# A change to a kernel

A Trainium2 kernel in Tile for eight cores. Each change is traced through the code before it is run; then its result is given, and at the end why.

## The inputs

From the reference program:

~~~python
kernel_name = 'mk_conv_preact_d2_conv_nchw256_r2_2fc7af'
~~~

The reference program's inputs, by name, type and shape, before any split over the cores:

~~~text
x: bfloat16 [4, 128, 48, 48]
L0_conv_w_offset: bfloat16 [27, 128, 3, 3]
L0_conv_b_offset: bfloat16 [27]
L0_conv_w_conv: bfloat16 [128, 128, 3, 3]
L0_conv_b_conv: bfloat16 [128]
L0_conv_gamma: bfloat16 [128]
L0_conv_beta: bfloat16 [128]
L1_conv_weight: bfloat16 [128, 128, 3, 3]
L1_conv_bias: bfloat16 [128]
~~~

## The kernel

This version passes the check below.

~~~python
import contextlib
import ml_dtypes
import numpy as np
import concourse.bass as bass
from concourse import mybir
from concourse.libnrt import PhysicalAddress, get_dma_mask_from_physical, logical_to_physical_core_id
BF = mybir.dt.bfloat16
F32 = mybir.dt.float32
ACT = mybir.ActivationFunctionType
ALU = mybir.AluOpType
ALL8 = [list(range(8))]
def input_shard_spec():
    return {"x": (("core_a", "core_b"), None, None, None)}
def V(ap, off, dims):
    return bass.AP(ap.tensor, ap.offset + off, [list(ap.ap[0])] + [list(d) for d in dims])
H = W = 48
HW = H * W
PR, PC = 30, 56
NP = 24 * 48
NF = 4
FC = NP // NF
def kernel(tc, ins, outs):
    nc = tc.nc
    x, out = ins["x"], outs[0]
    p = np.arange(128)
    pr, pc = (p % 32) // 8, p % 8
    by = np.zeros((128, 10, 10), np.float32)
    bx = np.zeros((128, 10, 16), np.float32)
    for k in range(9):
        by[:, k] = (pr + k // 3 + 2)[:, None] - np.arange(10)[None]
        bx[:, k] = (pc + k % 3 + 3)[:, None] - np.arange(16)[None]
    GRP, GRP2, SELB, SELG, ONE, EPS, CB, NCST = 260, 388, 516, 518, 526, 654, 656, 676
    NDVE, NACT = 1536, 768
    cst = np.zeros((128, NCST), np.float32)
    cst[:, :100] = by.reshape(128, 100)
    cst[:, 100:260] = bx.reshape(128, 160)
    same = (p[:, None] // 4 == p[None] // 4).astype(np.float32)
    cst[:, GRP:GRP + 128] = same * (0.25 * NDVE / HW)
    cst[:, GRP2:GRP2 + 128] = same * (0.25 / HW)
    for r in range(16):
        cst[r, SELB + r % 2] = (-1.0 if r % 2 == 0 else 1.0) / 8.0
        cst[r, SELG + 2 * (r // 4) + r % 2] = (-1.0 if r % 2 == 0 else 1.0) / 2.0
    cst[16, SELB + 1] = 1.0
    cst[16, SELG + 1 : SELG + 8 : 2] = 1.0
    cst[0, ONE:ONE + 128] = 1.0
    cst[0, EPS + 1] = 1e-5
    cst[:, CB:CB + 8] = (pr + 2)[:, None] - np.arange(8)[None]
    cst[:, CB + 8:CB + 20] = (pc + 2)[:, None] - np.arange(12)[None]
    c_f = nc.inline_tensor(cst, "cst_f32")
    far = np.zeros((128, 291), np.float32)
    gy, gx = p // 32 % 2, p // 64
    for j in range(81):
        b, k, tx = j // 27, j % 27 // 3, j % 3
        far[:, j] = 8 * b + 4 * gy + pr + k // 3 - 1
        far[:, 81 + j] = far[:, j] + 24
        far[:, 162 + j] = 16 * tx + 8 * gx + pc + k % 3 - 1
    far[:, 243:291] = np.arange(48)
    c_far = nc.inline_tensor(far, "cst_far")
    c_os = nc.inline_tensor((p[:, None] % 32 == np.arange(27)[None]).astype(ml_dtypes.bfloat16), "cst_os")
    c_id = nc.inline_tensor(np.eye(128).astype(ml_dtypes.bfloat16), "cst_id")
    c_gf = nc.inline_tensor(np.concatenate([np.eye(128), same * 0.25], 1).astype(np.float32), "cst_gf")
    with (
        tc.sbuf_pool(name="const", bufs=1) as cp,
        tc.sbuf_pool(name="work", bufs=2) as wp,
        tc.psum_pool(name="pg", bufs=3) as pgp,
        tc.psum_pool(name="ms", bufs=2) as pp,
        contextlib.ExitStack() as stack,
        tc.manual_schedule(engines={mybir.EngineType.PE, mybir.EngineType.Activation, mybir.EngineType.DVE, mybir.EngineType.Pool}),
    ):
        def ps(dt=F32):
            return pp.tile([128, 512 if dt == F32 else 1024], dt, name="ms", tag="ms")
        pid_v = nc.vector.partition_id()
        half_v, img_v = pid_v % 2, pid_v // 2
        pid_p = nc.gpsimd.partition_id()
        half_p = pid_p % 2
        xr = cp.tile([128, HW], BF, name="xr")
        xd = x[:, :, :, :].rearrange("b c h w -> (b c) (h w)")
        nc.sync.dma_start(out=xr[:, 0:1024], in_=xd[:, 0:1024])
        nc.scalar.dma_start(out=xr[:, NDVE:HW], in_=xd[:, NDVE:HW])
        nc.sync.dma_start(out=xr[:, 1024:NDVE], in_=xd[:, 1024:NDVE])
        cf = cp.tile([128, NCST], F32, name="cf")
        nc.scalar.dma_start(out=cf[:], in_=c_f[:, :])
        won = cp.tile([27, 1152], BF, name="won")
        nc.sync.dma_start(out=won[:], in_=ins["L0_conv_w_offset"][:, :, :, :].rearrange("o c a b -> o (c a b)"))
        osel = cp.tile([128, 27], BF, name="osel")
        nc.sync.dma_start(out=osel[:], in_=c_os[:, :])
        ident = cp.tile([128, 128], BF, name="ident")
        nc.sync.dma_start(out=ident[:], in_=c_id[:, :])
        boff = cp.tile([32, 1], BF, name="boff")
        nc.sync.dma_start(out=boff[0:27, :], in_=ins["L0_conv_b_offset"][:].unsqueeze(1))
        wcn = cp.tile([128, 1152], BF, name="wcn")
        nc.sync.dma_start(out=wcn[:], in_=ins["L0_conv_w_conv"][:, :, :, :].rearrange("o c a b -> o (c a b)"))
        w1n = cp.tile([128, 1152], BF, name="w1n")
        nc.sync.dma_start(out=w1n[:], in_=ins["L1_conv_weight"][:, :, :, :].rearrange("o c a b -> o (c a b)"))
        vecs = cp.tile([128, 3], BF, name="vecs")
        for i, n in enumerate(("L0_conv_gamma", "L0_conv_beta", "L1_conv_bias")):
            nc.sync.dma_start(out=vecs[:, i : i + 1], in_=ins[n][:].unsqueeze(1))
        gf = cp.tile([128, 256], F32, name="gf")
        nc.sync.dma_start(out=gf[:], in_=c_gf[:, :])
        sums = wp.tile([128, 2], F32, name="sums")
        bo = cp.tile([128, 1], F32, name="bo")
        nc.gpsimd.memset(bo[:], 0.0)
        warm = wp.tile([128, 1], F32, name="warm")
        nc.scalar.activation(warm[:], bo[:], ACT.Sigmoid)
        mhalf = cp.tile([128, 1], F32, name="mhalf")
        nc.gpsimd.memset(mhalf[:], -0.5)
        zero = cp.tile([128, 512], BF, name="zero")
        nc.gpsimd.memzero(zero[:])
        def keep_warm(n):
            t = pgp.tile([128, 1024], F32, name="pg")
            for _ in range(n):
                nc.tensor.matmul(t[:, 0:512], zero[:, 0:128], zero[:], start=True, stop=True)
        keep_warm(6)
        swb = [cp.tile([128, 2880], BF, name=f"swb{i}") for i in range(2)]
        nc.vector.memset(swb[0][:].bitcast(F32), 0.0)
        xh = cp.tile([128, PR, PC], BF, name="xh")
        nc.gpsimd.memzero(xh[:])
        woT = cp.tile([128, 9, 32], BF, name="woT")
        nc.gpsimd.memzero(woT[:])
        nc.gpsimd.memset(swb[1][:].bitcast(F32), 0.0)
        xn2 = cp.tile([128, 26 * 50], BF, name="xn2")
        nc.gpsimd.memzero(xn2[:])
        nc.gpsimd.tensor_copy(bo[0:27, :], boff[0:27, :])
        def rsqrt_chain(t, tag):
            gm = cp.tile([128, 4], F32, name="gm" + tag)
            nc.vector.tensor_copy(gm[:, 0:2], t[:, 0:2])
            nc.vector.scalar_tensor_tensor(gm[:, 2:3], gm[:, 0:1], gm[:, 0:1], gm[:, 1:2], op0=ALU.mult, op1=ALU.subtract, reverse1=True)
            nc.gpsimd.tensor_tensor(gm[:, 3:4], gm[:, 2:3], mhalf[:], op=ALU.pow)
            return gm
        t = ps()
        nc.tensor.matmul(t[:, 0:2], cf[0:1, ONE:ONE + 128], cf[0:1, EPS:EPS + 2], start=True, stop=False)
        st1 = wp.tile([128, 3, 6], F32, name="st1")
        for i in range(3):
            nc.vector.bn_stats(st1[:, i, :], xr[:, i * 512 : i * 512 + 512])
        junk = wp.tile([128, NACT], BF, name="junk")
        nc.scalar.activation(junk[:], xr[:, NDVE:HW], ACT.Identity, accum_out=sums[:, 0:1])
        nc.scalar.activation(junk[:], xr[:, NDVE:HW], ACT.Square, accum_out=sums[:, 1:2])
        pid_s = nc.scalar.partition_id()
        half_s, img_s = pid_s % 2, pid_s // 2
        mv = wp.tile([128, 2], F32, name="mv")
        nc.vector.bn_aggr(mv[:], st1[:].rearrange("p a b -> p (a b)"))
        nc.vector.scalar_tensor_tensor(mv[:, 1:2], mv[:, 0:1], mv[:, 0:1], mv[:, 1:2], op0=ALU.mult, op1=ALU.add)
        nc.tensor.matmul(t[:, 0:2], cf[:, GRP2:GRP2 + 128], sums[:], start=False, stop=False)
        nc.tensor.matmul(t[:, 0:2], cf[:, GRP:GRP + 128], mv[:], start=False, stop=True)
        tw = ps(BF)
        for k in range(9):
            nc.tensor.transpose(tw[:, k * 32 : k * 32 + 27], V(won[:], k, [[9, 128]]), ident[:27, :27])
        nc.scalar.copy(woT[:, :, 0:27], V(tw[:], 0, [[32, 9], [1, 27]]))
        gm1 = gm = rsqrt_chain(t, "1")
        nc.vector.tensor_scalar(
            xh[:, bass.ds(3 - 3 * half_v, 27), 4:52],
            xr[:, bass.ds(half_v * (21 * 48), 27 * 48)].rearrange("p (r c) -> p r c", c=48),
            gm[:, 0:1], gm[:, 3:4], ALU.subtract, ALU.mult)
        def wtrans(dst, src):
            t = pgp.tile([128, 2048], BF, name="pg")
            for k in range(9):
                nc.tensor.transpose(t[:, k * 128 : k * 128 + 128], V(src[:], k, [[9, 128]]), ident[:])
            nc.scalar.copy(dst[:].rearrange("p a b -> p (a b)"), t[:, 0:1152])
        wcT = cp.tile([128, 9, 128], BF, name="wcT")
        w1T = cp.tile([128, 9, 128], BF, name="w1T")
        wtrans(wcT, wcn)
        xl = cp.tile([128, NP], BF, name="xl")
        xe = cp.tile([128, 48], BF, name="xe")
        o_my = cp.tile([128, NP], BF, name="o_my")
        ost = cp.tile([128, 4, 6], F32, name="ost")
        edge = cp.tile([128, 96], BF, name="edge")
        edges = cp.tile([128, 8 * 96], BF, name="edges")
        smine = cp.tile([2, 128], F32, name="smine")
        smine2 = cp.tile([2, 128], F32, name="smine2")
        f_all = [cp.tile([128, 8, FC], BF, name=f"f_all{i}") for i in range(NF)]
        o4, o4s, om, a, h, hm, mk, cols, xw, xp, xT, sT, pg, po = ({} for _ in range(14))
        oms = cp.tile([128, 9 * 27], F32, name="oms")
        mk0 = cp.tile([128, 10], BF, name="mk0")
        nc.gpsimd.memset(mk0[:], 0.0)
        def off_conv(b):
            o4[b] = ps() if b == 0 else pgp.tile([128, 1024], F32, name="pg")
            for rnd in range(3):
                for j, ks in enumerate(((0, 1, 2), (3, 4), (5, 6), (7, 8))):
                    if rnd < len(ks):
                        k = ks[rnd]
                        ky, kx = k // 3, k % 3
                        nc.tensor.matmul(
                            o4[b][32 * j : 32 * j + 32, 0:384], woT[:, k, :],
                            V(xh[:], (8 * b + ky + 2) * PC + kx + 3, [[8, 6], [PC, 8], [1, 8]]),
                            start=(rnd == 0), stop=(rnd == len(ks) - 1), tile_position=(0, 32 * j))
        def off_evac(b, t0, t1):
            o4s[b, t0] = wp.tile([128, 384], BF, name="o4s")
            nc.scalar.activation(o4s[b, t0][:, 0 : (t1 - t0) * 128], o4[b][:, t0 * 128 : t1 * 128], ACT.Identity, bias=bo[:])
        def off_sum(b, t0, t1):
            om[b, t0] = ps()
            for i in range(t1 - t0):
                nc.tensor.matmul(om[b, t0][:, i * 27 : i * 27 + 27], o4s[b, t0][:, i * 128 : i * 128 + 128], osel[:], start=True, stop=True)
        def off_out(b, t0, t1):
            nc.scalar.copy(oms[:, (3 * b + t0) * 27 : (3 * b + t1) * 27], om[b, t0][:, 0 : (t1 - t0) * 27])
        def last_in():
            a[4] = wp.tile([128, 260], F32, name="a0", bufs=1)
            nc.gpsimd.tensor_tensor(V(a[4][:], 0, [[20, 5], [2, 10], [1, 2]]), V(oms[:], 216, [[4, 5], [0, 10], [2, 2]]),
                                    V(cf[:], 0, [[20, 5], [1, 10], [10, 2]]), op=ALU.add)
            nc.gpsimd.tensor_tensor(V(a[4][:], 100, [[32, 5], [2, 16], [1, 2]]), V(oms[:], 217, [[4, 5], [0, 16], [2, 2]]),
                                    V(cf[:], 100, [[32, 5], [1, 16], [16, 2]]), op=ALU.add)
        def last_abs():
            nc.scalar.activation(mk0[:, 0:9], oms[:, 234:243], ACT.Sigmoid)
            nc.scalar.activation(a[4][:], a[4][:], ACT.Abs)
        def last_hats():
            h[4] = wp.tile([128, 260], BF, name="h0", bufs=1)
            nc.vector.tensor_scalar(h[4][:], a[4][:], 1.0, 0.0, ALU.subtract, ALU.min)
        def last_mask():
            hm[4] = wp.tile([128, 100], BF, name="hm0", bufs=1)
            nc.gpsimd.tensor_tensor(V(hm[4][:], 0, [[20, 5], [2, 10], [1, 2]]), V(h[4][:], 0, [[20, 5], [2, 10], [1, 2]]),
                                    V(mk0[:], 0, [[2, 5], [0, 10], [1, 2]]), op=ALU.mult)
        def last_weights():
            sw = wp.tile([128, 1600], BF, name="sw0", bufs=1)
            nc.vector.tensor_tensor(
                V(sw[:], 0, [[320, 5], [32, 10], [2, 16], [1, 2]]),
                V(hm[4][:], 0, [[20, 5], [2, 10], [0, 16], [1, 2]]),
                V(h[4][:], 100, [[32, 5], [0, 10], [2, 16], [1, 2]]), op=ALU.mult)
            sT[4] = wp.tile([128, 800], F32, name="sT0", bufs=1)
            nc.vector.transpose(sT[4][:], sw[:].bitcast(F32))
        def pair_in(q, e, src, o):
            a[q] = wp.tile([128, 360], F32, name="a", bufs=4)
            e.tensor_tensor(V(a[q][:], 0, [[16, 9], [2, 8], [1, 2]]), V(src, o, [[2, 9], [0, 8], [27, 2]]),
                            V(cf[:], CB, [[0, 9], [1, 8], [0, 2]]), op=ALU.add)
            e.tensor_tensor(V(a[q][:], 144, [[24, 9], [2, 12], [1, 2]]), V(src, o + 1, [[2, 9], [0, 12], [27, 2]]),
                            V(cf[:], CB + 8, [[0, 9], [1, 12], [0, 2]]), op=ALU.add)
        def pair_abs(q, src, o):
            nc.scalar.activation(a[q][:], a[q][:], ACT.Abs)
            mk[q] = wp.tile([128, 18], BF, name="mk")
            nc.scalar.activation(V(mk[q][:], 0, [[2, 9], [1, 2]]), V(src, o + 18, [[1, 9], [27, 2]]), ACT.Sigmoid)
        def pair_hats(q):
            h[q] = wp.tile([128, 360], BF, name="h")
            nc.vector.tensor_scalar(h[q][:], a[q][:], 1.0, 0.0, ALU.subtract, ALU.min)
        def pair_mask(q, e):
            hm[q] = wp.tile([128, 144], BF, name="hm")
            e.tensor_tensor(V(hm[q][:], 0, [[16, 9], [2, 8], [1, 2]]), V(h[q][:], 0, [[16, 9], [2, 8], [1, 2]]),
                            V(mk[q][:], 0, [[2, 9], [0, 8], [1, 2]]), op=ALU.mult)
        def pair_weights(q):
            sw = swb[q % 2]
            for ky in range(3):
                nc.vector.tensor_tensor(
                    V(sw[:], ky * 992 + 2, [[322, 3], [32, 8], [2, 12], [1, 2]]),
                    V(hm[q][:], ky * 48, [[16, 3], [2, 8], [0, 12], [1, 2]]),
                    V(h[q][:], 144 + ky * 72, [[24, 3], [0, 8], [2, 12], [1, 2]]), op=ALU.mult)
        def pair_trans(q, kys):
            if 0 in kys:
                sT[q] = wp.tile([128, 1440], F32, name="sT")
            for ky in kys:
                r0, nr = ((0, 8), (0, 10), (2, 8))[ky]
                view = [[160, 3], [1, nr * 16]]
                nc.vector.transpose(V(sT[q][:], ky * 480 + r0 * 16, view), V(swb[q % 2][:].bitcast(F32), ky * 480 + r0 * 16, view))
        def windows(n):
            b, tx = divmod(n, 3)
            xw[n] = wp.tile([128, 640], BF, name="xw", bufs=9)
            for gx in range(2):
                nc.gpsimd.tensor_copy(
                    V(xw[n][:], gx * 64, [[128, 5], [32, 2], [16, 2], [1, 16]]),
                    V(xh[:], 8 * b * PC + 16 * tx + 8 * gx, [[2 * PC, 5], [4 * PC, 2], [PC, 2], [1, 16]]))
        def xtrans(n):
            xp[n] = ps(BF)
            for jb in range(5):
                nc.tensor.transpose(xp[n][:, jb * 128 : jb * 128 + 128], xw[n][:, jb * 128 : jb * 128 + 128], ident[:])
        def xt_evac(n, e):
            xT[n] = wp.tile([128, 5, 128], BF, name="xT", bufs=6)
            (nc.scalar.copy if e is nc.scalar else e.tensor_copy)(xT[n][:].rearrange("p a b -> p (a b)"), xp[n][:, 0:640])
        def sample(n):
            pg[n] = [pgp.tile([128, 1024], F32, name="pg") for _ in range(2)]
            sb = sT[n // 2][:].bitcast(BF)
            for jb in range(5) if n == 8 else (1, 2, 3, 0, 4):
                for g in range(4):
                    sg, o = sb[32 * g : 32 * g + 32, :], (g % 2) * 512
                    if n == 8:
                        lo, hi, mov = 0, 320, V(sg, jb * 64, [[320, 5], [1, 64]])
                    else:
                        k0, k1 = (3 if jb == 4 else 0), (6 if jb == 0 else 9)
                        lo, hi = k0 * 32, k1 * 32
                        mov = V(sg, k0 * 320 + jb * 64 + n % 2, [[320, k1 - k0], [2, 32]])
                    nc.tensor.matmul(pg[n][g // 2][:, o + lo : o + hi], xT[n][32 * g : 32 * g + 32, jb, :], mov,
                                     start=(jb == (0 if n == 8 else 1)), stop=(jb == 4), tile_position=(32 * g, 0))
        def evac(n, *engines):
            b, tx = divmod(n, 3)
            if tx == 0:
                cols[b] = wp.tile([128, 10, 384], BF, name="cols")
            for i, e in enumerate(engines):
                if n == 8:
                    dst = V(cols[b][:], tx * 128 + i * 64, [[32, 2], [768, 5], [384, 2], [1, 32]])
                    src = V(pg[n][i][:], 0, [[512, 2], [64, 5], [1, 2], [2, 32]])
                else:
                    dst = V(cols[b][:], tx * 128 + i * 64, [[32, 2], [384, 9], [1, 32]])
                    src = V(pg[n][i][:], 0, [[512, 2], [32, 9], [1, 32]])
                (nc.vector.tensor_copy if e is nc.vector else nc.scalar.copy)(dst, src)
        def conv(b, t0, t1, into=None):
            po[b, t0] = ps() if into is None else po[into]
            o = 0 if into is None else (t0 - into[1]) * 128
            for k in range(9):
                nc.tensor.matmul(po[b, t0][:, o : o + (t1 - t0) * 128], wcT[:, k, :], cols[b][:, k, t0 * 128 : t1 * 128], start=(k == 0), stop=(k == 8))
        def conv_evac(b, t0, t1):
            nc.scalar.copy(V(o_my[:], b * 384 + t0 * 16, [[8, 2 * (t1 - t0)], [48, 8], [1, 8]]),
                           V(po[b, t0][:], 0, [[64, 2 * (t1 - t0)], [8, 8], [1, 8]]))
        act, dve = nc.scalar, nc.vector
        windows(0)
        windows(1)
        off_conv(0)
        off_evac(0, 0, 2)
        off_conv(1)
        off_sum(0, 0, 2)
        off_evac(0, 2, 3)
        pair_in(0, dve, om[0, 0][:], 0)
        off_evac(1, 0, 3)
        pair_abs(0, om[0, 0][:], 0)
        off_out(0, 0, 2)
        off_sum(0, 2, 3)
        off_out(0, 2, 3)
        off_sum(1, 0, 3)
        off_out(1, 0, 3)
        windows(2)
        windows(3)
        xtrans(0)
        off_conv(2)
        xt_evac(0, dve)
        pair_hats(0)
        pair_mask(0, dve)
        pair_in(1, nc.gpsimd, oms[:], 54)
        off_evac(2, 0, 3)
        pair_weights(0)
        xtrans(1)
        xt_evac(1, act)
        pair_abs(1, oms[:], 54)
        pair_trans(0, (0, 1))
        off_sum(2, 0, 3)
        off_out(2, 0, 3)
        pair_hats(1)
        pair_mask(1, nc.gpsimd)
        pair_in(2, nc.gpsimd, oms[:], 108)
        windows(4)
        windows(5)
        pair_trans(0, (2,))
        sall = cp.tile([17, 128], F32, name="sall")
        sall2 = cp.tile([17, 128], F32, name="sall2")
        vf = cp.tile([128, 3], F32, name="vf")
        sel2 = cp.tile([17, 2], F32, name="sel2")
        reach = wp.tile([128, 1], F32, name="reach")
        top = wp.tile([1, 1], F32, name="top")
        flag = wp.tile([1, 1], mybir.dt.int32, name="flag")
        for q in range(4):
            A, B = 2 * q, 2 * q + 1
            sample(A)
            if q == 3:
                conv(1, 0, 3)
            evac(A, act, act)
            if A + 2 < 9:
                xtrans(A + 2)
            if q < 2:
                pair_abs(q + 2, oms[:], 54 * (q + 2))
            if q == 2:
                last_abs()
                conv_evac(0, 0, 3)
            if A + 2 < 9:
                xt_evac(A + 2, act)
            if q < 3:
                pair_weights(q + 1)
            sample(B)
            if B + 2 < 9:
                xtrans(B + 2)
            evac(B, act, act if q < 3 else dve)
            if q == 1:
                conv(0, 0, 3)
                nc.vector.tensor_reduce(reach[:], V(oms[:], 0, [[27, 9], [1, 18]]), axis=mybir.AxisListType.XY, op=ALU.max, apply_absolute_value=True)
            if q < 3:
                pair_trans(q + 1, (0, 1))
            if q < 2:
                pair_hats(q + 2)
                pair_mask(q + 2, nc.gpsimd)
            if q == 2:
                last_hats()
                last_mask()
            if q < 3:
                pair_trans(q + 1, (2,))
            if q == 0:
                pair_in(3, nc.gpsimd, oms[:], 162)
                windows(6)
                windows(7)
            if q == 1:
                last_in()
                windows(8)
                nc.gpsimd.memset(sall[:], 1e-5)
                nc.gpsimd.memset(sall2[:], 1e-5)
                nc.gpsimd.tensor_copy(vf[:], vecs[:])
            if B + 2 < 9:
                xt_evac(B + 2, dve)
            if q == 2:
                nc.vector.bn_stats(ost[:, 0, :], po[0, 0][:, 0:384])
                t = ps()
                nc.tensor.transpose(t[0:1, 0:128], reach[:], gf[:, 0:128])
                nc.vector.tensor_reduce(top[:], t[0:1, 0:128], axis=mybir.AxisListType.X, op=ALU.max)
                nc.vector.tensor_scalar(flag[:], top[:], 2.0, None, ALU.is_gt)
                nc.gpsimd.tensor_copy(xl[:], xr[:, bass.ds(half_p * NP, NP)])
                nc.gpsimd.tensor_copy(xe[:], xr[:, bass.ds(NP - half_p * 48, 48)])
                cc = stack.enter_context(tc.collective(replica_groups=ALL8, shared_outs=[edges[:], sall[0:16, :], sall2[0:16, :]] + [f[:] for f in f_all], sems=7))
                last_weights()
                nc.vector.tensor_copy(sel2[:], cf[0:17, bass.ds(img_v * 2 + SELG, 2)])
        sample(8)
        far_off = nc.values_load(flag[:], min_val=0, max_val=1)
        conv_evac(1, 0, 3)
        conv(2, 0, 2)
        evac(8, dve, act)
        nc.vector.bn_stats(ost[:, 1, :], po[1, 0][:, 0:384])
        nc.vector.bn_stats(ost[:, 2, :], po[2, 0][:, 0:256])
        conv(2, 2, 3)
        conv_evac(2, 0, 2)
        nc.vector.bn_stats(ost[:, 3, :], po[2, 2][:, 0:128])
        conv_evac(2, 2, 3)
        with tc.If(far_off > 0):
            with (
                tc.sbuf_pool(name="far", bufs=1) as fp,
                tc.sbuf_pool(name="far2", bufs=2) as fp2,
            ):
                ft = fp.tile([128, 291], F32, name="ft")
                nc.sync.dma_start(out=ft[:], in_=c_far[:, :])
                xf = fp.tile([128, HW], BF, name="xf")
                nc.vector.tensor_scalar(xf[:], xr[:], gm1[:, 0:1], gm1[:, 3:4], ALU.subtract, ALU.mult)
                xfT = fp.tile([128, 18, 128], BF, name="xfT")
                for i in range(18):
                    t = ps(BF)
                    nc.tensor.transpose(t[:, 0:128], xf[:, i * 128 : i * 128 + 128], ident[:])
                    nc.vector.tensor_copy(xfT[:, i, :], t[:, 0:128])
                pos = fp.tile([128, 3, 81], F32, name="pos")
                def picked(o, step):
                    return V(oms[:], o, [[81, 3], [step, 9], [27, 3]])
                base = fp.tile([128, 81], F32, name="base")
                nc.vector.tensor_copy(base[:], ft[:, bass.ds(half_v * 81, 81)])
                shape = [[27, 3], [3, 9], [1, 3]]
                nc.vector.tensor_tensor(V(pos[:], 0, shape), picked(0, 2), V(base[:], 0, shape), op=ALU.add)
                nc.vector.tensor_tensor(V(pos[:], 81, shape), picked(1, 2), V(ft[:], 162, shape), op=ALU.add)
                nc.scalar.activation(V(pos[:], 162, shape), picked(18, 1), ACT.Sigmoid)
                fcols = fp.tile([128, 81 * 128], BF, name="fcols")
                with tc.For_i(0, 81) as j:
                    ah = fp2.tile([128, 96], F32, name="ah")
                    nc.vector.tensor_scalar(ah[:, 0:48], ft[:, 243:291], pos[:, 0, bass.ds(j, 1)], None, ALU.subtract)
                    nc.vector.tensor_scalar(ah[:, 48:96], ft[:, 243:291], pos[:, 1, bass.ds(j, 1)], None, ALU.subtract)
                    nc.scalar.activation(ah[:], ah[:], ACT.Abs)
                    hh = fp2.tile([128, 96], BF, name="hh")
                    nc.scalar.activation(hh[:], ah[:], ACT.Relu, bias=1.0, scale=-1.0)
                    nc.vector.tensor_scalar(hh[:, 0:48], hh[:, 0:48], pos[:, 2, bass.ds(j, 1)], None, ALU.mult)
                    fw = fp2.tile([128, HW], BF, name="fw")
                    nc.vector.tensor_tensor(fw[:].rearrange("p (r c) -> p r c", c=48), V(hh[:], 0, [[1, 48], [0, 48]]),
                                            V(hh[:], 48, [[0, 48], [1, 48]]), op=ALU.mult)
                    fwT = fp2.tile([128, 18, 128], BF, name="fwT")
                    for u, v in ((0, 8), (8, 16), (16, 18)):
                        t = ps(BF)
                        for i in range(u, v):
                            nc.tensor.transpose(t[:, (i - u) * 128 : (i - u) * 128 + 128], fw[:, i * 128 : i * 128 + 128], ident[:])
                        nc.vector.tensor_copy(fwT[:, u:v, :], V(t[:], 0, [[128, v - u], [1, 128]]))
                    t = ps()
                    for i in range(18):
                        nc.tensor.matmul(t[:, 0:128], xfT[:, i, :], fwT[:, i, :], start=(i == 0), stop=(i == 17))
                    nc.vector.tensor_copy(fcols[:, bass.ds(j * 128, 128)], t[:, 0:128])
                for b in range(3):
                    t = ps()
                    for k in range(9):
                        nc.tensor.matmul(t[:, 0:384], wcT[:, k, :], fcols[:, (b * 9 + k) * 384 : (b * 9 + k) * 384 + 384], start=(k == 0), stop=(k == 8))
                    nc.vector.tensor_copy(V(o_my[:], b * 384, [[8, 6], [48, 8], [1, 8]]), V(t[:], 0, [[64, 6], [8, 8], [1, 8]]))
                for i, (u, v) in enumerate(((0, 384), (384, 768), (768, 1024), (1024, 1152))):
                    nc.vector.bn_stats(ost[:, i, :], o_my[:, u:v])
        nc.gpsimd.tensor_copy(V(edge[:], 0, [[48, 2], [1, 48]]), V(o_my[:], 0, [[23 * 48, 2], [1, 48]]))
        omv = wp.tile([128, 2], F32, name="omv")
        nc.vector.bn_aggr(omv[:], ost[:].rearrange("p a b -> p (a b)"))
        nc.vector.scalar_tensor_tensor(omv[:, 1:2], omv[:, 0:1], omv[:, 0:1], omv[:, 1:2], op0=ALU.mult, op1=ALU.add)
        t = ps()
        nc.tensor.transpose(t[0:2, 0:128], omv[:], gf[:, 0:128])
        nc.vector.tensor_copy(smine[:], t[0:2, 0:128])
        i0 = cc.remote_dma_broadcast_einops(sall[0:16, :], smine[:], remote_sem=cc.sems[0], repeat="R p f -> S (R p) f")
        i1 = cc.remote_dma_broadcast_einops(edges[:].rearrange("p (r f) -> p r f", r=8), edge[:], remote_sem=cc.sems[1], repeat="R p f -> S p R f")
        wtrans(w1T, w1n)
        cc.wait_inc(cc.sems[0], i0, acquire=[sall[:]])
        cc.wait_inc(cc.sems[1], i1, acquire=[edges[:]])
        t = ps()
        nc.tensor.matmul(t[:, 0:2], sall[:], cf[0:17, SELB:SELB + 2], start=True, stop=True)
        keep_warm(10)
        gm = rsqrt_chain(t, "b")
        ab = wp.tile([128, 2], F32, name="ab")
        nc.vector.tensor_tensor(ab[:, 0:1], gm[:, 3:4], vf[:, 0:1], op=ALU.mult)
        nc.vector.scalar_tensor_tensor(ab[:, 1:2], gm[:, 0:1], ab[:, 0:1], vf[:, 1:2], op0=ALU.mult, op1=ALU.add)
        y1 = cp.tile([128, NP], BF, name="y1")
        x1 = cp.tile([128, NP], BF, name="x1")
        st2 = wp.tile([128, 3, 6], F32, name="st2")
        for i in range(3):
            s = slice(i * 384, i * 384 + 384)
            if i == 0:
                nc.vector.tensor_scalar(y1[:, s], o_my[:, s], ab[:, 0:1], ab[:, 1:2], ALU.mult, ALU.add)
                nc.vector.scalar_tensor_tensor(x1[:, s], y1[:, s], 0.0, xl[:, s], op0=ALU.max, op1=ALU.add)
            else:
                nc.scalar.activation(y1[:, s], o_my[:, s], ACT.Relu, bias=ab[:, 1:2], scale=ab[:, 0:1])
                nc.vector.tensor_tensor(x1[:, s], y1[:, s], xl[:, s], op=ALU.add)
            nc.vector.bn_stats(st2[:, i, :], x1[:, s])
        mv = wp.tile([128, 2], F32, name="mv2")
        nc.vector.bn_aggr(mv[:], st2[:].rearrange("p a b -> p (a b)"))
        nc.vector.scalar_tensor_tensor(mv[:, 1:2], mv[:, 0:1], mv[:, 0:1], mv[:, 1:2], op0=ALU.mult, op1=ALU.add)
        t = ps()
        nc.tensor.matmul(t[0:2, 0:128], mv[:], gf[:, 128:256], start=True, stop=True)
        keep_warm(3)
        nc.vector.tensor_copy(smine2[:], t[0:2, 0:128])
        i0 = cc.remote_dma_broadcast_einops(sall2[0:16, :], smine2[:], remote_sem=cc.sems[2], repeat="R p f -> S (R p) f")
        cc.wait_inc(cc.sems[2], i0, acquire=[sall2[:]])
        ye = wp.tile([128, 48], BF, name="ye")
        nc.scalar.activation(ye[:], edges[:, bass.ds(img_s * 192 + 96 - half_s * 48, 48)], ACT.Relu, bias=ab[:, 1:2], scale=ab[:, 0:1])
        nc.gpsimd.tensor_tensor(ye[:], ye[:], xe[:], op=ALU.add)
        t = ps()
        nc.tensor.matmul(t[:, 0:2], sall2[:], sel2[:], start=True, stop=True)
        keep_warm(6)
        gm = rsqrt_chain(t, "2")
        nc.vector.tensor_scalar(V(xn2[:], 51, [[50, 24], [1, 48]]), V(x1[:], 0, [[48, 24], [1, 48]]), gm[:, 0:1], gm[:, 3:4], ALU.add, ALU.mult)
        nc.vector.tensor_scalar(xn2[:, bass.ds(25 * 50 + 1 - half_v * 1250, 48)], ye[:], gm[:, 0:1], gm[:, 3:4], ALU.add, ALU.mult)
        for i in range(NF):
            t = ps()
            for k in range(9):
                ky, kx = k // 3, k % 3
                nc.tensor.matmul(t[:, 0:FC], w1T[:, k, :], V(xn2[:], (i * (24 // NF) + ky) * 50 + kx, [[50, 24 // NF], [1, 48]]),
                                 start=(k == 0), stop=(k == 8))
            nc.vector.scalar_tensor_tensor(f_all[i][:, 0, :], t[:, 0:FC], vf[:, 2:3], x1[:, i * FC : i * FC + FC], op0=ALU.add, op1=ALU.add)
        od = out[:, :, :, :].rearrange("b c h w -> c b (h w)").rearrange("c b (s i f) -> c b s i f", s=2, i=NF)
        for arm in tc.SwitchCoreId([mybir.EngineType.Pool, mybir.EngineType.SP, mybir.EngineType.Activation]):
            rank = arm.logical % 8
            chip = [logical_to_physical_core_id(arm.logical - rank + r, arm.node_id_4, trn_type="TRN2") for r in range(8)]
            masks = [get_dma_mask_from_physical(c, chip[0]) for c in chip]
            for i in range(NF):
                if rank == 0:
                    cc.wait_inc(cc.sems[3 + i], sum(m.bit_count() for m in masks[1:]), acquire=[f_all[i][:]])
                    for s in range(2):
                        (nc.scalar if s else nc.sync).dma_start(
                            out=od[:, :, s, i, :], in_=f_all[i][:].rearrange("p (b s) f -> p b s f", b=4)[:, :, s, :])
                else:
                    to = PhysicalAddress.from_phys(chip[0], node_id=arm.node_id_4)
                    cc.remote_dma(f_all[i][:, rank, :], f_all[i][:, 0, :], remote_sem=cc.sems[3 + i],
                                  pid=to.pnc, routing_id=to.rid, dma_engine_mask=masks[rank])
~~~

## The check

Each version is built for the chip and then run in the instruction-level simulator with its race detector on. The run must end, and the outputs must be finite and agree with the reference within bounds. A version can fail by a data race, a semaphore race, a deadlock, NaN or inf, wrong values, a read of memory that it has not written, or a refusal by the build. The simulator fills memory that was never written with NaN and refuses most reads of bytes that still belong to an earlier tile. Tile gives a tile its slot at its first write; tiles of one tag take their slots in the order in which the code first writes them, while other ready work may be reordered; a deadlock over slots is found when the kernel is built.

## Change 1, to the kernel above

~~~diff
--- before.py
+++ after.py
@@ -159,6 +159,7 @@
         wcT = cp.tile([128, 9, 128], BF, name="wcT")
         w1T = cp.tile([128, 9, 128], BF, name="w1T")
         wtrans(wcT, wcn)
+        keep_warm(3)
         xl = cp.tile([128, NP], BF, name="xl")
         xe = cp.tile([128, 48], BF, name="xe")
         o_my = cp.tile([128, NP], BF, name="o_my")
@@ -187,7 +188,7 @@
             o4s[b, t0] = wp.tile([128, 384], BF, name="o4s")
             nc.scalar.activation(o4s[b, t0][:, 0 : (t1 - t0) * 128], o4[b][:, t0 * 128 : t1 * 128], ACT.Identity, bias=bo[:])
         def off_sum(b, t0, t1):
-            om[b, t0] = ps()
+            om[b, t0] = pgp.tile([128, 1024], F32, name="pg") if (b, t0) == (0, 0) else ps()
             for i in range(t1 - t0):
                 nc.tensor.matmul(om[b, t0][:, i * 27 : i * 27 + 27], o4s[b, t0][:, i * 128 : i * 128 + 128], osel[:], start=True, stop=True)
         def off_out(b, t0, t1):
@@ -309,29 +310,33 @@
         off_out(0, 0, 2)
         off_sum(0, 2, 3)
         off_out(0, 2, 3)
+        xtrans(0)
         off_sum(1, 0, 3)
         off_out(1, 0, 3)
         windows(2)
         windows(3)
-        xtrans(0)
         off_conv(2)
+        keep_warm(2)
         xt_evac(0, dve)
         pair_hats(0)
         pair_mask(0, dve)
         pair_in(1, nc.gpsimd, oms[:], 54)
+        pair_in(2, nc.gpsimd, oms[:], 108)
         off_evac(2, 0, 3)
         pair_weights(0)
         xtrans(1)
-        xt_evac(1, act)
         pair_abs(1, oms[:], 54)
         pair_trans(0, (0, 1))
         off_sum(2, 0, 3)
+        keep_warm(3)
         off_out(2, 0, 3)
+        xt_evac(1, act)
+        pair_abs(2, oms[:], 108)
         pair_hats(1)
         pair_mask(1, nc.gpsimd)
-        pair_in(2, nc.gpsimd, oms[:], 108)
         windows(4)
         windows(5)
+        pair_in(3, nc.gpsimd, oms[:], 162)
         pair_trans(0, (2,))
         sall = cp.tile([17, 128], F32, name="sall")
         sall2 = cp.tile([17, 128], F32, name="sall2")
@@ -345,25 +350,28 @@
             sample(A)
             if q == 3:
                 conv(1, 0, 3)
-            evac(A, act, act)
-            if A + 2 < 9:
-                xtrans(A + 2)
-            if q < 2:
-                pair_abs(q + 2, oms[:], 54 * (q + 2))
+            if q == 1:
+                pair_abs(3, oms[:], 162)
             if q == 2:
                 last_abs()
+            evac(A, act, act)
+            if q < 3:
+                xtrans(A + 2)
+                xt_evac(A + 2, act)
+                pair_weights(q + 1)
+            if q == 2:
                 conv_evac(0, 0, 3)
-            if A + 2 < 9:
-                xt_evac(A + 2, act)
+            sample(B)
             if q < 3:
-                pair_weights(q + 1)
-            sample(B)
-            if B + 2 < 9:
                 xtrans(B + 2)
+            if q == 2:
+                xtrans(8)
             evac(B, act, act if q < 3 else dve)
             if q == 1:
                 conv(0, 0, 3)
                 nc.vector.tensor_reduce(reach[:], V(oms[:], 0, [[27, 9], [1, 18]]), axis=mybir.AxisListType.XY, op=ALU.max, apply_absolute_value=True)
+            if q == 2:
+                xt_evac(8, act)
             if q < 3:
                 pair_trans(q + 1, (0, 1))
             if q < 2:
@@ -374,20 +382,19 @@
                 last_mask()
             if q < 3:
                 pair_trans(q + 1, (2,))
+                xt_evac(B + 2, dve)
             if q == 0:
-                pair_in(3, nc.gpsimd, oms[:], 162)
                 windows(6)
                 windows(7)
+                last_in()
             if q == 1:
-                last_in()
                 windows(8)
                 nc.gpsimd.memset(sall[:], 1e-5)
                 nc.gpsimd.memset(sall2[:], 1e-5)
                 nc.gpsimd.tensor_copy(vf[:], vecs[:])
-            if B + 2 < 9:
-                xt_evac(B + 2, dve)
             if q == 2:
-                nc.vector.bn_stats(ost[:, 0, :], po[0, 0][:, 0:384])
+                last_weights()
+                nc.vector.bn_stats(ost[:, 0, :], o_my[:, 0:384])
                 t = ps()
                 nc.tensor.transpose(t[0:1, 0:128], reach[:], gf[:, 0:128])
                 nc.vector.tensor_reduce(top[:], t[0:1, 0:128], axis=mybir.AxisListType.X, op=ALU.max)
@@ -395,14 +402,13 @@
                 nc.gpsimd.tensor_copy(xl[:], xr[:, bass.ds(half_p * NP, NP)])
                 nc.gpsimd.tensor_copy(xe[:], xr[:, bass.ds(NP - half_p * 48, 48)])
                 cc = stack.enter_context(tc.collective(replica_groups=ALL8, shared_outs=[edges[:], sall[0:16, :], sall2[0:16, :]] + [f[:] for f in f_all], sems=7))
-                last_weights()
                 nc.vector.tensor_copy(sel2[:], cf[0:17, bass.ds(img_v * 2 + SELG, 2)])
         sample(8)
         far_off = nc.values_load(flag[:], min_val=0, max_val=1)
         conv_evac(1, 0, 3)
         conv(2, 0, 2)
         evac(8, dve, act)
-        nc.vector.bn_stats(ost[:, 1, :], po[1, 0][:, 0:384])
+        nc.vector.bn_stats(ost[:, 1, :], o_my[:, 384:768])
         nc.vector.bn_stats(ost[:, 2, :], po[2, 0][:, 0:256])
         conv(2, 2, 3)
         conv_evac(2, 0, 2)
~~~

### Trace

1. The hunks in order.
 - `keep_warm(3)` after `wtrans(wcT, wcn)`: a new "pg" tile (2 banks).
 - `om[0, 0]` moves from tag "ms" (1 bank) to "pg".
 - `xtrans(0)` goes ahead of `off_sum(1, 0, 3)`. `keep_warm(2)` and `keep_warm(3)` are added ("pg").
 - `pair_in(2)`, `pair_abs(2)`, `pair_in(3)` come earlier (tags "a", "mk", buffer `oms`). `xt_evac(1, act)` comes later.
 - Loop head: `pair_abs(3)` and `last_abs` go ahead of `evac(A)`. `xtrans(8)` and `xt_evac(8, act)` move from q=3 to q=2.
 - Loop tail: `last_in` moves to q=0, `xt_evac(B + 2, dve)` earlier, `last_weights` ahead of the collective.
 - `bn_stats` for `ost` rows 0 and 1 read `o_my` (SBUF, BF) in place of `po` (PSUM).

2. Rule for the slots. PE, Activation, DVE and Pool run in written order, so a data dependency that points backwards in the text cannot close a cycle. A cycle needs a tile whose slot is freed by an instruction written after the tile's first write. The tags below are therefore run by hand.

3. "pg", 3 slots s0..s2, counted here as if taken in rotation: keep_warm(6) s0, wtrans s1, keep_warm(3) s2, `o4[1]` s0, `om[0,0]` s1, `o4[2]` s2, keep_warm(2) s0, keep_warm(3) s1, `sample(0)` s2 and s0, `sample(1)` s1 and s2.
 - `om[0,0]` needs at most the wcT copy on Activation, written earlier.
 - keep_warm(2) needs at most `o4[1]` free: `off_evac(1, 0, 3)` is earlier.
 - keep_warm(3) needs at most `om[0,0]` free. Its readers are `pair_in(0, dve, ...)`, `pair_abs(0, ...)` and `off_out(0, 0, 2)`, all earlier.
 - `sample(0)` on s2 needs at most `off_evac(2, 0, 3)`, earlier. Each later sample needs the preceding `evac` calls, all written before it. No forward wait.

4. "ms" before the loop, 2 slots: stats `t`, `tw`, `o4[0]`, `om[0,2]`, `xp[0]`, `om[1,0]`, `xp[1]`, `om[2,0]`.
 - `xp[0]` takes the slot of `o4[0]`, whose last reader `off_evac(0, 2, 3)` is earlier.
 - `om[1,0]` takes the slot of `om[0,2]`, freed by `off_out(0, 2, 3)`, earlier.
 - `xp[1]` and `om[2,0]` need `xt_evac(0, dve)` and `off_out(1, 0, 3)`, both earlier. With `xt_evac(1, act)` delayed, both slots stay held, but nothing new on "ms" is written until `xtrans(2)`, after both readers.

5. "ms" in the loop. q=0: `xp[2]`, `xp[3]`; each is evacuated in the same trip. q=1: `xp[4]` is freed by `xt_evac(4, act)`; `xp[5]` and `po[0,0]` then hold both slots; `xt_evac(5, dve)` ends the trip.
 - q=2: `xtrans(6)` uses the slot of `xp[5]`. Could `xtrans(7)` and `xtrans(8)`, which hold both slots, wait on `po[0,0]` for ever? `xt_evac(6, act)` and `conv_evac(0, 0, 3)` both stand above `sample(B)`, and the late reader `bn_stats(... po[0, 0] ...)` is gone. Both slots are free.
 - The flag tile `t = ps()` comes after `xt_evac(8, act)` and `xt_evac(7, dve)`. With `bn_stats` left on `po[0,0]` this would have been tight; the switch to `o_my` is what removes it.
 - q=3: `po[1,0]` and the flag tile; `conv(2, 0, 2)` uses the flag tile's slot after its `tensor_reduce`; `conv(2, 2, 3)` needs `conv_evac(1, 0, 3)`, earlier.

6. SBUF tags.
 - "a" has 4 slots for q=0..3, so early `pair_in(2)` and `pair_in(3)` find free ones.
 - "mk" has 2: `mk[2]` needs `pair_mask(0, dve)`, earlier; `mk[3]` at q=1 needs `pair_mask(1, ...)`, earlier.
 - "h" and "hm" 2: index 2 at q=0 needs `pair_weights(0)`; index 3 at q=1 needs `pair_weights(1)` of q=0.
 - "xT" has 6, now written 0..6, 8, 7. The eighth tile needs `sample(1)`, the ninth `sample(2)`; both long past.
 - "cols" 2: `cols[2]` at `evac(6)` needs `conv(0, 0, 3)` of q=1. "sT" 2: `sT[3]` at q=2 needs samples 2 and 3.

7. Are the moved reads written first? `pair_in(2)` reads `oms` from 108; `off_out(1, 0, 3)` writes 81..161 above it. `pair_in(3)` reads from 162 and `last_in` from 216; `off_out(2, 0, 3)` writes 162..242 above both. `last_abs` at q=2 reads `a[4]` of q=0. `xtrans(8)` at q=2 reads `windows(8)` of q=1. `last_weights` follows `last_hats` and `last_mask` of the same trip, and `sT[4]` precedes `sample(8)`.

8. Coverage after the regrouping: `xtrans` and `xt_evac` run for 2,4,6 (A+2), 3,5,7 (B+2), 8, and 0,1 before the loop, once each. `pair_abs` runs 0,1,2,3; `pair_weights` 0..3. None is lost or doubled.

9. `bn_stats(ost[:, 0, :], o_my[:, 0:384])`: `conv_evac(0, 0, 3)` writes `[[8, 6], [48, 8], [1, 8]]` from 0, which is all 384 elements, on Activation earlier in q=2. Row 1 follows `conv_evac(1, 0, 3)`, which fills 384..767. The cross-engine read follows a tracked write. Statistics over 384 bf16-rounded elements shift by far less than output rounding, and the `If` branch already takes them from `o_my`.

10. PSUM collisions. `om[0,0]` is read by DVE and Activation, whose same-bank accesses are serialised within a tensor. Could the unread keep_warm(2), in s0 by the count of step 3, collide with `sample(0)`'s row tiles 64 and 96 there? Different row tiles of one tiling mode in one bank and quadrant are the hazard. The keep_warm matmul uses all 128 rows, so it shares row groups with them, and the Trainium skill's TensorE page states that matmuls start and complete in program order. In addition, `off_sum(2, ...)`, `keep_warm(3)` and waits on evacuated operands lie between. No overlap follows.

11. Operands: Pool still reads only SBUF (`oms`, `h`, `mk`). `pair_in(0, dve, om[0, 0][:], 0)` has one PSUM input and one SBUF input. Space is unchanged: 3×2 + 2×1 banks is 8. The semaphores and the collective's position against the `sall` memsets are untouched.

12. No fault is found. The riskiest new access is `xtrans(8)` with both "ms" slots contested at q=2; `conv_evac(0, 0, 3)` ahead of `sample(B)`, with `bn_stats` on `o_my`, closes it. The forecast is a pass.

Verdict before the run: it passes the check (chance of passing: 89 in 100).

### Result

The version passed the check.

## Why change 1 passed

A near version deadlocked:

~~~text
concourse.bass_interp.DeadlockException: Deadlock detected!
Tile ms_612 (needed by I-613, InstMatmult from kernel.py::261) is waiting for a slot of tag 'ms' (without tag= or offset=, a tile's tag is its name) of pool 'ms' (bufs=2); all of that tag's slots are held by ms_520, ms_606.
If the tiles on a line above must be live at the same time, raise bufs= for their tag or give some of them another tag.
Core 0, ins I-614, InstMatmult from kernel.py::261 deadlocked waiting for instruction I-613, InstMatmult from kernel.py::261 to start in instruction I-614
[cut]
~~~

From that version to this one:

~~~diff
--- before.py
+++ after.py
@@ -360,4 +360,6 @@
                 xt_evac(A + 2, act)
                 pair_weights(q + 1)
+            if q == 2:
+                conv_evac(0, 0, 3)
             sample(B)
             if q < 3:
@@ -370,5 +372,4 @@
                 nc.vector.tensor_reduce(reach[:], V(oms[:], 0, [[27, 9], [1, 18]]), axis=mybir.AxisListType.XY, op=ALU.max, apply_absolute_value=True)
             if q == 2:
-                conv_evac(0, 0, 3)
                 xt_evac(8, act)
             if q < 3:
@@ -394,5 +395,5 @@
             if q == 2:
                 last_weights()
-                nc.vector.bn_stats(ost[:, 0, :], po[0, 0][:, 0:384])
+                nc.vector.bn_stats(ost[:, 0, :], o_my[:, 0:384])
                 t = ps()
                 nc.tensor.transpose(t[0:1, 0:128], reach[:], gf[:, 0:128])
@@ -408,5 +409,5 @@
         conv(2, 0, 2)
         evac(8, dve, act)
-        nc.vector.bn_stats(ost[:, 1, :], po[1, 0][:, 0:384])
+        nc.vector.bn_stats(ost[:, 1, :], o_my[:, 384:768])
         nc.vector.bn_stats(ost[:, 2, :], po[2, 0][:, 0:256])
         conv(2, 2, 3)
~~~

The tightest place is `xtrans(8)` at q=2, on tag "ms" with 2 slots. `xp[7]` holds one and `po[0, 0]` held the other.

In the near version `bn_stats(ost[:, 0, :], po[0, 0][:, 0:384])` kept `po[0, 0]` alive. It stands after `xt_evac(B + 2, dve)` on the same in-order DVE queue. Its message says ms_612 waits while ms_520 and ms_606 hold the tag. Line 261 is the transpose in `xtrans`. ms_606 and ms_612 stand one tile and five transposes apart, as only `xtrans(7)` and `xtrans(8)` do, so they are `xp[7]` and `xp[8]`. Counting tiles and instructions back from ms_606 puts ms_520 at `po[0, 0]`.

`xt_evac(7)` could not free `xp[7]`. The check says that tiles of one tag are first written in code order, and `xt_evac(8, act)` writes its "xT" tile before `xt_evac(B + 2, dve)` writes its own. So `xp[8]` needs a slot, `xT[7]` must follow `xT[8]`, `xT[8]` needs `xp[8]`, and `bn_stats` stands behind `xT[7]`. The build finds that cycle, and no program results.

This version reads `o_my[:, 0:384]`, so the last reader of `po[0, 0]` is `conv_evac(0, 0, 3)`, placed before `sample(B)`. Its data need only q=1's `conv(0, 0, 3)`, and the work ahead of it on Activation is written earlier too. With the slot of `xp[6]`, freed by `xt_evac(6, act)`, that gives `xp[7]` and `xp[8]` one slot each. The `bn_stats` swap alone would likely suffice, since the old `conv_evac` place still preceded `xt_evac(8, act)` on Activation; not run.

In the earlier passing kernel `xtrans(8)` came at q=3, after `bn_stats`.

On a chip. No chip run of this version is shown, and a pass in the simulator leaves that open.

The trace in hindsight. Step 5 decided it, naming `conv_evac(0, 0, 3)` and the missing `bn_stats` reader. It is false in one place: "would have been tight" set the danger at the flag tile, whereas the near version, with `bn_stats` on `po[0, 0]`, deadlocks, by the line and the ids of its message, at `xtrans(8)`, ahead of that tile.

Step 6 recounts correctly, "0..6, 8, 7", with the eighth and ninth tiles after samples 1 and 2. It did not draw from that order that `xT[7]` must wait for `xT[8]`, the link that closes the near version's cycle.

Step 9's "far less than output rounding" is a guess about size; the run settles that the values stay within bounds. The run also settles the slot doubts of steps 3 to 6 for the build.

To carry over. When a transpose is hoisted in a two-slot PSUM tag, list the last reader of every held tile, and check whether code order on another tag, here "xT" written 8 before 7, forces that reader behind the hoisted tile.
